# A change to a kernel

A Trainium2 kernel in raw Bass. Each change is traced through the code before it is run; then its result is given, and at the end why.

## The inputs

The reference program's inputs, by name, type and shape:

~~~text
L0_attn_hidden_states: float32 [4, 256, 512]
L0_attn_Wq: float32 [4096, 512]
L0_attn_Wk: float32 [1024, 512]
L0_attn_Wv: float32 [1024, 512]
L0_attn_Wo: float32 [512, 4096]
L0_attn_Wg: float32 [4096, 512]
L0_attn_Win: float32 [32, 512]
L0_attn_dt_bias: float32 [32]
L0_attn_A_log_bias: float32 [32]
L0_attn_gnorm_w: float32 [128]
L0_ffn_w_gate: float32 [1376, 512]
L0_ffn_w_up: float32 [1376, 512]
L0_ffn_w_down: float32 [512, 1376]
L0_c: float32 [4, 512]
L0_wmod: float32 [512, 3072]
~~~

## The kernel

This version passes the check below. Parts that the changes do not touch are left out, as marked.

~~~python
from contextlib import ExitStack
import concourse.bass as bass
from concourse import mybir
ALU = mybir.AluOpType
ACT = mybir.ActivationFunctionType
F32 = mybir.dt.float32
F32R = mybir.dt.float32r
P = 128
B, L, HID = 4, 256, 512
H, KVH, D = 32, 8, 128
CHUNK = 128
INTER = 1376
EPS = 1e-5
GRP = H // KVH
KT = HID // P
NT = B * L // P
CPB = L // CHUNK
IT = -(-INTER // P)
HALF = B * L // 2
assert CHUNK == P and D == P and CPB == 2 and HALF == 512 and GRP == 4 and NT == 8
# ... lines 21 to 31 left out
SA, CA, GA, SB, CB, GB = range(6)
# ... lines 33 to 36 left out
def three_products(pe, out, w_hi, w_lo, x_hi, x_lo, first, last):
    pe.matmul(out, w_hi, x_hi, start=first, stop=False)
    pe.matmul(out, w_hi, x_lo, start=False, stop=False)
    return pe.matmul(out, w_lo, x_hi, start=False, stop=last)
def build(nc, x_in, cT_in, wmod_in, wq_in, wg_in, wkv_in, wo_in, win_in, rows_in, gnorm_in,
          wgu_in, wd_in, cst_in, out):
    modrow = nc.dram_tensor("modrow", (2, B * HID), F32, kind="Internal").ap()
    gT_dram = nc.dram_tensor("gT_dram", (H, B * L), F32, kind="Internal").ap()
    with ExitStack() as outer:
# ... lines 46 to 51 left out
        tok = sb("tok", [P, NT, 3, H])
        modT = sb("modT", [P, 4, KT, B])
# ... lines 54 to 58 left out
        block_attention(nc, cst, x1, hT_hi, hT_lo, tok, modT, gnorm, ident, modrow, gT_dram,
                        x_in, cT_in, wmod_in, wq_in, wg_in, wkv_in, wo_in, win_in, rows_in,
                        gnorm_in, cst_in, wgu_in, norm_rows, raw_pair)
        block_ffn(nc, x1, hT_hi, hT_lo, modT, ident, modrow, wgu_in, wd_in, out, norm_rows,
                  raw_pair)
class Norm:
    def __init__(self, ctx, nc, tag, rows, x1, hT_hi, hT_lo, shift, scale, ident, banks,
                 in_place, hf, rows_given=False):
        def sb(name, shape, dt=F32):
            return ctx.enter_context(nc.sbuf_tensor(name + tag, shape, dt))
        def sem(name):
            return ctx.enter_context(nc.semaphore(name + tag))
        self.nc, self.x1, self.hT_hi, self.hT_lo = nc, x1, hT_hi, hT_lo
        self.shift, self.scale, self.ident = shift, scale, ident
# ... lines 73 to 85 left out
        self.turned = sem("turned")
# ... lines 87 to 96 left out
    def vector_var(self, dve, i):
        dve.wait_ge(self.mv_done, (i + 1) * NT // 2)
        self.nc.vector.tensor_scalar(self.var[:, self.half(i)], self.mv[:, self.half(i), 1], EPS, None,
                                     ALU.add).then_inc(self.var_done, 1)
    def scalar_rstd(self, act, i):
# ... lines 102 to 105 left out
        nc.scalar.activation(self.rstd[:, self.half(i)], var, ACT.Exp, scale=-0.5)\
# ... lines 107 to 109 left out
    def vector_normalise(self, dve, t):
        if t % (NT // 2) == 0 and not self.rows_given:
            dve.wait_ge(self.rstd_done, t // (NT // 2) + 1)
        if t >= 4 and not self.in_place:
            dve.wait_ge(self.turned, t - 3)
# ... lines 115 to 119 left out
    def tensor_turn(self, pe, t):
# ... lines 121 to 123 left out
        for k in range(KT):
            last = self.nc.tensor.transpose(self.bank(t)[:, k], self.xn_of(t)[:, k * P:(k + 1) * P],
                                            self.ident)
        last.then_inc(self.turned, 1)
    def scalar_modulate(self, act, t):
        b = t // CPB
        act.wait_ge(self.turned, t + 1)
        if t >= self.hf_slots:
            act.wait_ge(self.lo_done, t - self.hf_slots + 1)
        for k in range(KT):
            last = self.nc.scalar.activation(self.hf[:, t % self.hf_slots, k], self.bank(t)[:, k], ACT.Identity,
                                             bias=self.shift[:, k, b:b + 1],
                                             scale=self.scale[:, k, b:b + 1])
        last.then_inc(self.hf_done, 1)
# ... lines 138 to 148 left out
def block_attention(nc, cst, x1, hT_hi, hT_lo, tok, modT, gnorm, ident, modrow, gT_dram,
                    x_in, cT_in, wmod_in, wq_in, wg_in, wkv_in, wo_in, win_in, rows_in,
                    gnorm_in, cst_in, wgu_in, norm_rows, raw_pair):
    with ExitStack() as ctx:
        def sb(name, shape, dt=F32):
            return ctx.enter_context(nc.sbuf_tensor(name, shape, dt))
        def ps(name):
            return ctx.enter_context(nc.psum_tensor(name, [P, HALF], F32))
        def sem(name):
            return ctx.enter_context(nc.semaphore(name))
        wq_hi, wq_lo = (sb(n, [P, GRP, KT, D], F32R) for n in ("wq_hi", "wq_lo"))
        wg_hi, wg_lo = (sb(n, [P, GRP, KT, D], F32R) for n in ("wg_hi", "wg_lo"))
        wkv_hi, wkv_lo = (sb(n, [P, KT, 2 * D], F32R) for n in ("wkv_hi", "wkv_lo"))
        wo_hi, wo_lo = (sb(n, [P, GRP, HID], F32R) for n in ("wo_hi", "wo_lo"))
        raw_q, raw_g = sb("raw_q", [P, KT, D]), sb("raw_g", [P, KT, D])
        raw_kv, raw_o = raw_pair, sb("raw_o", [P, GRP, HID])
        qT = sb("qT", [P, 2, GRP, HALF])
        sg = sb("sg", [P, 2, GRP, HALF])
        dec = sb("dec", [P, 2, GRP, CPB, CHUNK])
        v_hi, v_lo = sb("v_hi", [P, 2, CPB, D], F32R), sb("v_lo", [P, 2, CPB, D], F32R)
        kT = sb("kT", [P, 2, CPB * CHUNK])
        qe = sb("qe", [P, 2, GRP, CHUNK])
        scal = sb("scal", [P, NT, 3, GRP])
        kr = sb("kr", [P, CPB, D])
        v = sb("v", [P, CPB, D])
        vw = sb("vw", [P, GRP, D])
        state = sb("state", [P, GRP, D])
        work = sb("work", [P, GRP, CHUNK])
        prob, z = work, work
        sq = work[:].rearrange("p h i -> p (h i)")
        prob_hi, prob_lo = (sb(n, [P, GRP, CHUNK], F32R) for n in ("prob_hi", "prob_lo"))
        sq_hi, sq_lo = sb("sq_hi", [P, HALF], F32R), sb("sq_lo", [P, HALF], F32R)
        rms = sb("rms", [P, HALF])
        z_hi, z_lo = sb("z_hi", [P, GRP, CHUNK], F32R), sb("z_lo", [P, GRP, CHUNK], F32R)
        sig = sb("sig", [P, HALF])
        q_cos, q_sin = sb("q_cos", [P, HALF]), sb("q_sin", [P, HALF])
        k_cos, k_sin = (q_cos[:, i * CPB * D:(i + 1) * CPB * D].rearrange("p (c d) -> p c d", c=CPB)
                        for i in range(2))
        prob_tail = sig[:].rearrange("p (h i) -> p h i", h=GRP)
        ones = sb("ones_r", [P, P], F32R)
        eps_col = sb("eps_col", [P, 1])
        future = sb("future", [P, CHUNK])
# ... lines 191 to 194 left out
        rows = vw[:, 1, 0:2 * H].rearrange("p (r h) -> p r h", r=2)
        rate = vw[:, 1, 2 * H:3 * H]
        cT, sig_c = (vw[:, 2, i * KT * B:(i + 1) * KT * B] for i in range(2))
        z1, za, zs, zs2, zq, gdec = (
            raw_o[:, i // 2, i % 2 * NT * H:(i % 2 + 1) * NT * H].rearrange("p (t h) -> p t h", h=H)
            for i in range(6))
        zT = gT = [sq[0:H], rms[0:H]]
        tri = state[:, 0]
        hf = dec[:, 1].rearrange("p (s h) c i -> p s (h c) i", s=2)
        wmod = {SA: qT[:, 1], CA: sg[:, 1]}
        mod_rows = sg[0:B, 0, 0:2]
        ps_rows = {SA: ps_q[0:B], CA: ps_g[0:B]}
        ps_modT = ps_o[:, 0:2 * KT * B].rearrange("p (m k b) -> p m k b", m=2, k=KT)
        ps_z, ps_glast = (ps_o[:, i * NT * H:(i + 1) * NT * H].rearrange("p (t h) -> p t h", h=H)
                          for i in range(2))
        ps_zT = ps_gT = [ps_st, ps_ss]
        wmod[GA] = raw_o
# ... lines 212 to 218 stand in the diff
        gmag = q_cos[0:B]
        ps_rows.update({GA: ps_q[0:B], GB: ps_g[0:B], SB: ps_kv[0:B], CB: ps_q[0:B]})
        ps_late_modT = ps_q[:, 0:2 * KT * B].rearrange("p (m k b) -> p m k b", m=2, k=KT)
        grow, x_again = raw_o, [qT[:, 0], sg[:, 0]]
        norm = Norm(ctx, nc, "1", norm_rows, x1, hT_hi, hT_lo, modT[:, 0], modT[:, 1], ident,
                    [ps_s, ps_y, ps_st, ps_ss], True, hf)
        norm2 = Norm(ctx, nc, "2", norm_rows, x1, None, None, None, None, None, None, True, None)
        cosT = cst[:, C_COST:C_COST + L].unsqueeze(1).broadcast_to([P, 2, L])
        sinT = cst[:, C_SINT:C_SINT + L].unsqueeze(1).broadcast_to([P, 2, L])
        cos_k = cst[:, C_COS:C_COS + L].rearrange("p (c d) -> p c d", c=CPB)
        sin_k = cst[:, C_SIN:C_SIN + L].rearrange("p (c d) -> p c d", c=CPB)
        wh_loaded = sem("wh_loaded")
# ... lines 231 to 246 left out
        ss_ready = sem("ss_ready")
# ... lines 248 to 262 left out
        expg_done = sem("expg_done")
        mask_done = sem("mask_done")
# ... lines 265 to 276 left out
        lnss_done = sem("lnss_done")
# ... lines 278 to 282 left out
        future_done = sem("future_done")
# ... lines 284 to 295 left out
        mod_turned = sem("mod_turned")
# ... lines 297 to 303 left out
        exp_done = sem("exp_done")
        cum_ready = sem("cum_ready")
        gT_ready = sem("gT_ready")
        gT_copied = sem("gT_copied")
        gT_stored = sem("gT_stored")
        gates_ready = sem("gates_ready")
        guard = sem("guard")
# ... lines 311 to 331 left out
        def scale_sum(engine, who, t):
            engine.tensor_tensor(x1[:, t], x1[:, t], grow[:, t // CPB], ALU.mult)\
                .then_inc(scaled[who], 1)
        def add_x(engine, queue, who, t, n):
            queue.wait_ge(scaled[who], n + 1)
            queue.wait_ge(xa_loaded[t // 4], 16)
            engine.tensor_tensor(x1[:, t], x1[:, t], x_again[t // 4][:, t % 4], ALU.add)\
                .then_inc(residual[who], 1)
        @block.sync
        def _(sp):
            def load_mod(m):
                if m == GB:
                    for k in range(KT):
                        sp.dma_start(wmod[m][k], wmod_in[m][:, k]).then_inc(mod_loaded[m], 16)
                else:
                    sp.dma_start(wmod[m][:], wmod_in[m]).then_inc(mod_loaded[m], 16)
# ... lines 348 to 360 left out
            def load_dec(g, b):
                bn = (b + 1) % B
                src = gT_dram[group_slice(g, b, GRP), bn * L:(bn + 1) * L]
                sp.dma_start(dec[:, bn % 2].rearrange("p h c i -> p h (c i)"),
                             src.partition_broadcast(P)).then_inc(dec_loaded, 16)
            sp.dma_start(cT, cT_in).then_inc(c_loaded, 16)
            for half, m in enumerate((SA, CA)):
                load_mod(m)
                a = half * NT // 2
                sp.dma_start(x1[:, a:a + NT // 2], x_in[a:a + NT // 2].rearrange("t p n -> p t n"))\
                    .then_inc(x_loaded[half], 16)
            load_kv(0)
            load_head(0, 0, True)
# ... lines 374 to 384 stand in the diff
                if t % 2 == 0 and next_batch:
                    sp.wait_ge(prob_done, g * 8 + (t + 1))
                    load_dec(g, t // 2)
                if next_group and t < GRP:
                    load_head(g + 1, t)
                if next_group and t == 1:
                    sp.wait_ge(wo_split, g + 2)
                    load_o(g + 1)
                if next_group and t == 2:
                    sp.wait_ge(kv_split, g + 1)
                    load_kv(g + 1)
                if not next_group and t == 1:
                    sp.wait_ge(wo_split, KVH + 1)
                    load_mod(GA)
                    load_mod(GB)
            def tail(g, t):
# ... lines 401 to 408 stand in the diff
                sp.dma_start(modrow[i].rearrange("(b n) -> b n", b=B), gates[i])\
                    .then_inc(rows_stored, 16)
            store_gate(0)
            sp.wait_ge(rows_stored, 16)
            sp.dma_start(grow[:].rearrange("p b n -> p (b n)"),
                         modrow[0].partition_broadcast(P)).then_inc(ga_loaded, 16)
            for i in range(2):
                sp.wait_ge(rows_ready, 4 + i)
                a = i * NT // 2
                sp.dma_start(x_again[i], x_in[a:a + NT // 2].rearrange("t p n -> p t n"))\
                    .then_inc(xa_loaded[i], 16)
            sp.wait_ge(rows_ready, 6)
# ... lines 421 to 425 left out
        def _(pe):
            def q_block(g, t, first=False):
# ... lines 428 to 432 left out
                for k in range(KT):
                    cut = slice(half * HALF, (half + 1) * HALF)
                    last = three_products(nc.tensor, ps_q[:], wq_hi[:, j, k], wq_lo[:, j, k],
                                          hT_hi[:, k, cut], hT_lo[:, k, cut], k == 0, k == KT - 1)
                last.then_inc(q_ready, 1)
            def g_block(g, t, k_from, k_to, first=False):
# ... lines 439 to 441 left out
                for k in range(k_from, k_to):
                    cut = slice(half * HALF, (half + 1) * HALF)
                    last = three_products(nc.tensor, ps_g[:], wg_hi[:, j, k], wg_lo[:, j, k],
                                          hT_hi[:, k, cut], hT_lo[:, k, cut], k == 0, k == KT - 1)
                if k_to == KT:
                    last.then_inc(g_ready, 1)
            def kv_batch(g, b):
# ... lines 449 to 453 left out
                for c in range(CPB):
                    cut = slice((bn * CPB + c) * P, (bn * CPB + c + 1) * P)
                    for k in range(KT):
                        last = three_products(nc.tensor, ps_kv[:, c * 2 * D:(c + 1) * 2 * D],
                                              hT_hi[:, k, cut], hT_lo[:, k, cut],
                                              wkv_hi[:, k], wkv_lo[:, k], k == 0, k == KT - 1)
                last.then_inc(kv_ready, 1)
            def k_turn(g, b):
                pe.wait_ge(kr_done, g * 4 + (b + 2))
                pe.wait_ge(v_done, g * 4 + (b + 2))
                for c in range(CPB):
                    last = nc.tensor.transpose(ps_kv[:, c * P:(c + 1) * P], kr[:, c], ident)
                last.then_inc(kt_ready, 1)
            def out_product(g, t):
# ... lines 468 to 471 left out
                for h in range(GRP):
                    last = three_products(nc.tensor, ps_o[:], z_hi[:, h], z_lo[:, h],
                                          wo_hi[:, h], wo_lo[:, h], h == 0, h == GRP - 1)
                last.then_inc(o_ready, 1)
            def weights(m, k):
                return wmod[m][k] if m == GB else wmod[m][:, k]
            def mod_row(m):
                pe.wait_ge(mod_loaded[m], 16 * KT if m == GB else 16)
                for k in range(KT):
                    last = nc.tensor.matmul(ps_rows[m], silu_c[:, k * B:(k + 1) * B], weights(m, k),
                                            start=k == 0, stop=k == KT - 1)
                last.then_inc(rows_ready, 1)
            def mod_turn(dest, source, count):
                pe.wait_ge(rows_copied, count)
                for i in range(2):
                    for k in range(KT):
                        last = nc.tensor.transpose(dest[:, i, k], source[:, i, k * P:(k + 1) * P],
                                                   ident[0:B, 0:B])
                last.then_inc(mod_turned, 1)
            def softplus_argument():
                for i in range(2):
                    for k in range(KT):
                        cut = slice(i * HALF, (i + 1) * HALF)
                        last = three_products(nc.tensor, ps_zT[i][:], win_hi[:, k], win_lo[:, k],
                                              hT_hi[:, k, cut], hT_lo[:, k, cut], k == 0, k == KT - 1)
                    last.then_inc(zT_ready, 1)
            def softplus_turn():
                for t in range(NT):
                    if t % 4 == 0:
                        pe.wait_ge(zT_copied, t // 4 + 1)
                    last = nc.tensor.transpose(ps_z[:, t], zT[t // 4][:, t % 4 * P:(t % 4 + 1) * P],
                                               ident[0:H, 0:H])
                last.then_inc(z_ready, 1)
# ... lines 505 to 519 stand in the diff
            pe.wait_ge(cst_loaded, 16)
            norm.tensor_turn(pe, 0)
            mod_turn(ps_modT, mod_rows, 2)
            for t in range(1, 6):
                norm.tensor_turn(pe, t)
            pe.wait_ge(norm.lo_done, CPB)
            kv_batch(0, -1)
            norm.tensor_turn(pe, 6)
            norm.tensor_turn(pe, 7)
            pe.wait_ge(norm.lo_done, NT // 2)
            q_block(0, -4, True)
            g_block(0, -4, 0, KT, True)
# ... lines 532 to 544 left out
            def scores(g, t):
# ... lines 546 to 548 left out
                nc.tensor.matmul(ps_s[:].rearrange("p (h i) -> p h i", h=GRP),
                                 kT[:, b % 2, c * P:(c + 1) * P], qT[:, half, :, rows_of(t)],
                                 start=True, stop=True).then_inc(s_ready, 1)
            def y_product(g, t):
                b, c = t // 2, t % 2
                if c == 1:
                    pe.wait_ge(qe_done, g * 4 + (b + 1))
                    pe.wait_ge(state_done, g * 4 + (b + 1))
                    for h in range(GRP):
# ... lines 558 to 564 left out
            def chunk_state(g, b):
                pe.wait_ge(vw_done, g * 4 + (b + 1))
                nc.tensor.matmul(ps_st[:].rearrange("p (h e) -> p h e", h=GRP), kr[:, 0],
# ... lines 568 to 592 left out
            def tail(g, t):
                b, c = t // 2, t % 2
                if t == 4:
                    scores(g, t)
                    mod_row(GA)
                    out_product(g, t)
                if c == 1:
                    pe.wait_ge(prob_done, g * 8 + (t + 1))
                y_product(g, t)
                if c == 0:
                    chunk_state(g, b)
                    scores(g, t + 1)
                if t == 4:
                    kv_batch(g, b)
                else:
# ... lines 608 to 613 stand in the diff
                if t == 5:
                    scores(g, t + 1)
                if t > 4:
# ... lines 617 to 625 stand in the diff
            out_product(KVH - 1, NT)
        @block.scalar
        def _(act):
            def swap(g, t, first=False):
                act.wait_ge(q_ready, g * 8 + (t + 5))
                if not first:
                    act.wait_ge(rope_done, g * 8 + (t + 4))
                nc.scalar.activation(q_sin[0:64], ps_q[64:128, :], ACT.Copy)
                nc.scalar.activation(q_sin[64:128], ps_q[0:64, :], ACT.Copy).then_inc(swap_done, 1)
            def exp_gate(g, t):
                act.wait_ge(g_ready, g * 8 + (t + 5))
                nc.scalar.activation(sig[:], ps_g[:], ACT.Exp, scale=-1.0).then_inc(esig_done, 1)
            def sigmoid(g, t):
# ... lines 639 to 641 left out
                nc.scalar.activation(sig[:], sig[:], ACT.Exp, scale=-1.0).then_inc(sig_done, 1)
            def exp_g(g, b):
                par = (b + 1) % 2
                act.wait_ge(dec_loaded, g * 64 + 16 * (b + 2))
                nc.scalar.activation(qe[:, par], dec[:, par, :, 1], ACT.Exp).then_inc(expg_done, 1)
            def decays(g, t):
                bn, c = t // 2 % B, t % 2
                if c == 0:
                    act.wait_ge(mask_done, g * 4 + (t // 2 + 1))
                    act.wait_ge(scal_done, g * 4 + (t // 2 + 1))
                for h in range(GRP):
                    cell = dec[:, bn % 2, h, c]
                    last = nc.scalar.activation(cell, cell, ACT.Exp,
                                                bias=scal[:, bn * CPB + c, 0, h:h + 1])
                last.then_inc(dec_done, 1)
            def copy_v(g, b):
# ... lines 658 to 660 left out
                ps_v = ps_kv[:].rearrange("p (c d) -> p c d", c=CPB)[:, :, D:2 * D]
                nc.scalar.activation(v[:], ps_v, ACT.Copy)
                nc.scalar.activation(v_hi[:, (b + 1) % 2], ps_v, ACT.Copy).then_inc(v_done, 1)
            def copy_kT(g, b):
                act.wait_ge(kt_ready, g * 4 + (b + 2))
                nc.scalar.activation(kT[:, (b + 1) % 2], ps_kv[:, 0:CPB * P], ACT.Copy)\
# ... lines 667 to 669 left out
            act.dma_start(tri, cst_in[:, C_TRI:C_END]).then_inc(small_loaded, 16)
# ... lines 671 to 674 left out
            nc.scalar.activation(sig_c, cT, ACT.Exp, scale=-1.0).then_inc(sigc_done, 1)
            norm.scalar_rstd(act, 0)
            for i, m in enumerate((SA, CA)):
                act.wait_ge(rows_ready, i + 1)
                nc.scalar.activation(mod_rows[:, i], ps_rows[m], ACT.Copy).then_inc(rows_copied, 1)
            act.wait_ge(small_loaded, 64)
            nc.scalar.activation(rate, rows[:, 1], ACT.Exp).then_inc(rate_done, 1)
            act.wait_ge(modT_done, 2)
            for t in range(NT):
                if t == 1:
                    norm.scalar_rstd(act, 1)
                norm.scalar_modulate(act, t)
            for t in range(-4, 0):
# ... lines 688 to 700 stand in the diff
                    for i in range(2):
                        act.wait_ge(zT_ready, i + 1)
                        nc.scalar.activation(zT[i], ps_zT[i][0:H], ACT.Copy).then_inc(zT_copied, 1)
                    act.wait_ge(chain, CHAIN_ABS)
                    nc.scalar.activation(za, za, ACT.Exp, scale=-1.0).then_inc(exp_done, 1)
# ... lines 706 to 713 stand in the diff
                    act.wait_ge(zlo_done, g * 8 + (t + 1))
                act.wait_ge(y_ready, g * 8 + (t + 1))
                nc.scalar.activation(sq, ps_y[:], ACT.Square).then_inc(sq_done, 1)
                nc.scalar.activation(sq_hi[:], ps_y[:], ACT.Square).then_inc(sqhi_done, 1)
            def copy_state(g, b):
                act.wait_ge(st_ready, g * 4 + (b + 1))
                nc.scalar.activation(state[:].rearrange("p h e -> p (h e)"), ps_st[:], ACT.Copy)\
                    .then_inc(state_done, 1)
            def inverse_rms(g, t):
                act.wait_ge(ss_ready, g * 8 + (t + 1))
                nc.scalar.activation(rms[:], ps_ss[:], ACT.Ln, bias=eps_col[:], scale=1.0 / D)\
                    .then_inc(lnss_done, 1)
                act.wait_ge(lnss_done, g * 8 + (t + 1))
                nc.scalar.activation(rms[:], rms[:], ACT.Exp, scale=-0.5).then_inc(rms_done, 1)
            def split_prob_hi(g, t):
                act.wait_ge(prob_done, g * 8 + (t + 1))
                nc.scalar.activation(prob_hi[:], prob[:], ACT.Copy).then_inc(phi_done, 1)
            def split_z_hi(g, t):
                act.wait_ge(z_done, g * 8 + (t + 1))
                nc.scalar.activation(z_hi[:], z[:], ACT.Copy).then_inc(zhi_done, 1)
            def step(g, t, project, next_batch, next_group):
# ... lines 735 to 742 left out
                decays(g, t + 1)
# ... lines 744 to 747 left out
                if c == 0:
                    copy_v(g, b)
                    exp_g(g, b)
            def tail(g, t):
                b, c = t // 2, t % 2
                if c == 0:
                    decays(g, t + 1)
                squares(g, t, True)
                if t == 5:
                    copy_kT(g, b)
                    decays(g, t + 1)
                if c == 0:
                    copy_state(g, b)
                if t == 4:
                    copy_v(g, b)
                    exp_g(g, b)
                inverse_rms(g, t)
# ... lines 765 to 773 stand in the diff
            norm2.scalar_rstd(act, 1)
        @block.vector
        def _(dve):
            def split_head_hi(g, j):
                dve.wait_ge(wh_loaded, g * 128 + 32 * (j + 1))
                split_hi(nc.vector, wq_hi[:, j], raw_q[:])
                split_hi(nc.vector, wg_hi[:, j], raw_g[:]).then_inc(wh_hi_done, 1)
            def split_head_lo_g(g, j):
                dve.wait_ge(wh_hi_done, g * 4 + (j + 1))
                split_lo(nc.vector, wg_lo[:, j], raw_g[:], wg_hi[:, j])
            def split_head_lo_q(g, j):
                split_lo(nc.vector, wq_lo[:, j], raw_q[:], wq_hi[:, j]).then_inc(wh_split, 1)
# ... lines 786 to 801 left out
            def copy_scalars(g, b, first=False):
                t0 = (b + 1) % B * CPB
                if first:
                    dve.wait_ge(chain, CHAIN_END)
                nc.vector.tensor_copy(scal[:, t0:t0 + CPB],
                                      tok[:, t0:t0 + CPB, :, group_slice(g, b, GRP)])\
                    .then_inc(scal_done, 1)
            def rotate_k(g, b, t=0):
                ps_k = ps_kv[:].rearrange("p (c d) -> p c d", c=CPB)
# ... lines 811 to 819 left out
                nc.vector.tensor_tensor(kr[:], k_cos, k_sin, ALU.add)\
# ... lines 821 to 828 left out
            def rotate_q_add(g, t):
# ... lines 830 to 832 left out
                nc.vector.tensor_tensor(qT[:, half, j], q_cos[:], q_sin[:], ALU.add)\
# ... lines 834 to 837 left out
            def gate(g, t):
                half, j = (t // 4 + 1) % 2, t % 4
                dve.wait_ge(sig_done, g * 8 + (t + 5))
                nc.vector.scalar_tensor_tensor(sg[:, half, j], ps_g[:], gnorm[:], sig[:],
                                               ALU.mult, ALU.mult).then_inc(sg_done, 1)
            def add_out(g, t):
                dve.wait_ge(o_ready, g * 8 + (t + 1))
                nc.vector.tensor_tensor(x1[:, (t - 1) % NT], x1[:, (t - 1) % NT], ps_o[:], ALU.add)\
                    .then_inc(sums_done, 1)
            def softplus_before_exp():
                dve.wait_ge(z_ready, 1)
                nc.vector.tensor_tensor(z1, ps_z, rows[:, 0].unsqueeze(1).broadcast_to([P, NT, H]),
                                        ALU.add).then_inc(chain, 1)
# ... lines 851 to 854 left out
            def softplus_argument_of_series():
                dve.wait_ge(exp_done, 1)
                nc.vector.tensor_scalar(zs2, za, 2.0, None, ALU.add).then_inc(chain, 1)
# ... lines 858 to 863 left out
            def softplus_series(part):
# ... lines 865 to 868 left out
                for n in range(INNER) if part == 0 else range(INNER, len(SERIES)):
                    odd = SERIES[n]
                    nc.vector.scalar_tensor_tensor(zq, zq, 1.0 / odd, zs2, ALU.add, ALU.mult)\
                        .then_inc(chain, 1)
                    dve.wait_ge(chain, CHAIN_SQUARE + 2 + n)
            def decay_rates():
                nc.vector.scalar_tensor_tensor(zq, zq, 1.0, zs, ALU.add, ALU.mult).then_inc(chain, 1)
                nc.vector.tensor_scalar(z1, z1, 0.0, None, ALU.max).then_inc(chain, 1)
                dve.wait_ge(chain, CHAIN_G - 2)
                nc.vector.scalar_tensor_tensor(tok[:, :, 1], zq, 2.0, z1, ALU.mult, ALU.add)\
# ... lines 879 to 881 left out
                nc.vector.scalar_tensor_tensor(gdec, tok[:, :, 1], -1.0,
                                               rate.unsqueeze(1).broadcast_to([P, NT, H]),
                                               ALU.mult, ALU.mult).then_inc(chain, 1)
            def chunk_end():
                dve.wait_ge(cum_ready, 1)
                dve.wait_ge(exp_done, 2)
                nc.vector.tensor_tensor(zs, ps_glast, tok[:, :, 0], ALU.add).then_inc(chain, 1)
            def state_weight():
                dve.wait_ge(exp_done, 3)
                nc.vector.tensor_tensor(tok[:, :, 2], zs, tok[:, :, 1], ALU.mult).then_inc(chain, 1)
            def guard_gate(i):
                row = ps_rows[(GA, GB)[i]]
                dve.wait_ge(rows_ready, 3 if i == 0 else 6)
                if i == 0:
                    dve.wait_ge(rope_done, H * 2)
                else:
                    dve.wait_ge(guard, GUARD_END)
                nc.vector.tensor_scalar(gmag, row, -1.0, None, ALU.mult).then_inc(guard, 1)
                dve.wait_ge(guard, GUARD_END * i + 1)
                nc.vector.tensor_tensor(gmag, gmag, row, ALU.max)
                nc.vector.tensor_scalar(gates[i], row, 0.0, 2.0, ALU.is_ge, ALU.mult).then_inc(guard, 1)
                dve.wait_ge(guard, GUARD_END * i + 2)
                nc.vector.tensor_scalar(gates[i], gates[i], -1.0, None, ALU.add).then_inc(guard, 1)
                dve.wait_ge(guard, GUARD_END * i + 3)
                nc.vector.scalar_tensor_tensor(gates[i], gmag, 0.25, gates[i], ALU.max, ALU.mult)\
                    .then_inc(guard, 1)
            dve.wait_ge(sigc_done, 1)
            nc.vector.tensor_scalar(sig_c, sig_c, 1.0, None, ALU.add).then_inc(siluc_done, 1)
# ... lines 910 to 916 left out
            norm.vector_var(dve, 0)
# ... lines 918 to 922 left out
            dve.wait_ge(mod_turned, 1)
            nc.vector.tensor_copy(modT[:, 0], ps_modT[:, 0]).then_inc(modT_done, 1)
            nc.vector.tensor_scalar(modT[:, 1], ps_modT[:, 1], 1.0, None, ALU.add).then_inc(modT_done, 1)
            norm.vector_stats(dve, 6)
            norm.vector_stats(dve, 7)
            norm.vector_var(dve, 1)
# ... lines 929 to 942 left out
                    dve.wait_ge(small_loaded, 64)
                    split_hi(nc.vector, win_hi, win).then_inc(win_split, 1)
                    dve.wait_ge(win_split, 1)
                    split_lo(nc.vector, win_lo, win, win_hi).then_inc(win_split, 1)
            dve.wait_ge(tables_loaded, 16)
            dve.wait_ge(win_split, 2)
            rotate_k(0, -1)
            for t in range(-4, 0):
                rotate_q_cos(0, t)
                if t == -4:
                    rotate_q_add(0, t)
                    split_head(0, 1)
# ... lines 955 to 960 stand in the diff
                if t == -3:
                    softplus_series(0)
                if t < -1:
                    gate(0, t)
                if t == -4:
                    split_head(0, 2)
                    softplus_before_exp()
                if t == -3:
                    softplus_series(1)
                    decay_rates()
# ... lines 971 to 978 stand in the diff
                early = tail and t > 4
                dest = prob_tail if tail else prob
                if early:
                    dve.wait_ge(plo_done, g * 8 + t)
                elif tail:
                    dve.wait_ge(sg_done, g * 8 + 8)
                else:
                    dve.wait_ge(zlo_done, g * 8 + (t + 1))
                dve.wait_ge(s_ready, g * 8 + (t + 1))
                dve.wait_ge(dec_done, g * 8 + (t + 1))
                for h in range(GRP):
                    last = nc.vector.scalar_tensor_tensor(
                        dest[:, h], ps_s[:, h * P:(h + 1) * P], scal[:, t, 1, h:h + 1],
                        dec[:, b % 2, h, c], ALU.mult, ALU.mult)
                last.then_inc(prob_done, 1)
# ... lines 994 to 1000 left out
            def gated_y(g, t):
# ... lines 1002 to 1006 left out
                nc.vector.tensor_tensor(z[:], ps_y[:].rearrange("p (h i) -> p h i", h=GRP),
                                        sg[:, half, :, rows_of(t)], ALU.mult).then_inc(zz_done, 1)
            def normed_z(g, t):
                dve.wait_ge(zz_done, g * 8 + (t + 1))
                dve.wait_ge(rms_done, g * 8 + (t + 1))
                nc.vector.tensor_tensor(z[:], z[:], rms[:].rearrange("p (h i) -> p h i", h=GRP),
# ... lines 1013 to 1016 left out
            def step(g, t, project, next_batch, next_group):
                b, c = t // 2, t % 2
                heads, keys = next_group and 1 <= t <= GRP, next_group and t == GRP + 1
# ... lines 1020 to 1036 left out
                if c == 0:
                    copy_scalars(g, b)
# ... lines 1039 to 1047 left out
            def tail(g, t):
                b, c = t // 2, t % 2
                if t == 4:
                    gate(g, t - 1)
                    probabilities(g, t, True)
                    split_prob_lo(g, t, True)
                    add_out(g, t)
                    guard_gate(0)
                gated_y(g, t)
                if t == 4:
                    copy_scalars(g, b)
                if t < NT - 1 and t != 5:
                    probabilities(g, t + 1, True)
                    split_prob_lo(g, t + 1, True)
                if t == 4:
# ... lines 1063 to 1071 stand in the diff
                split_z_lo(g, t)
                if t == 5:
                    probabilities(g, t + 1, True)
                    split_prob_lo(g, t + 1, True)
                if t == 6:
# ... lines 1077 to 1084 stand in the diff
                else:
                    dve.wait_ge(residual[1], tile - POOL_TILES + 1)
# ... lines 1087 to 1102 stand in the diff
                cells = dec[:, (b + 1) % 2].rearrange("p h c i -> p (h c) i")
                pool.wait_ge(expg_done, g * 4 + (b + 2))
                nc.gpsimd.tensor_tensor(cells, cells,
                                        future[:].unsqueeze(1).broadcast_to([P, GRP * CPB, CHUNK]),
                                        ALU.add).then_inc(mask_done, 1)
            def rotate_q_sin(g, t):
                pool.wait_ge(swap_done, g * 8 + (t + 5))
                q2 = q_sin[:].rearrange("p (b i) -> p b i", b=2)
                nc.gpsimd.tensor_tensor(q2, q2, sinT, ALU.mult).then_inc(qsin_done, 1)
            def weigh_v(g, b):
                bn = (b + 1) % B
                pool.wait_ge(v_done, g * 4 + (b + 2))
                split_lo(nc.gpsimd, v_lo[:, bn % 2], v[:], v_hi[:, bn % 2]).then_inc(vlo_done, 1)
                pool.wait_ge(scal_done, g * 4 + (b + 2))
                nc.gpsimd.tensor_tensor(
                    vw[:], v[:, 0].unsqueeze(1).broadcast_to([P, GRP, D]),
                    scal[:, bn * CPB, 2].unsqueeze(2).broadcast_to([P, GRP, D]), ALU.mult)\
                    .then_inc(vw_done, 1)
            def weigh_q(g, b):
                bn = (b + 1) % B
                pool.wait_ge(rope_done, g * 8 + (4 * ((b + 1) // 2) + 4))
                at = (bn % 2 * CPB + 1) * P
                nc.gpsimd.tensor_tensor(qe[:, bn % 2], qe[:, bn % 2], qT[:, bn // 2, :, at:at + P],
                                        ALU.mult).then_inc(qe_done, 1)
            nc.gpsimd.memset(eps_col[:], EPS)
            nc.gpsimd.memset(future[:], 0.0).then_inc(future_done, 1)
            nc.gpsimd.memset(ones[:].bitcast(F32), 1.0).then_inc(ones_done, 1)
            nc.gpsimd.memset(wo_hi[:].bitcast(F32), 0.0)
            nc.gpsimd.memset(wo_lo[:].bitcast(F32), 0.0).then_inc(wo_split, 1)
            nc.gpsimd.memset(z_hi[:].bitcast(F32), 0.0).then_inc(zhi_done, 1)
            nc.gpsimd.memset(z_lo[:].bitcast(F32), 0.0).then_inc(zlo_done, 1)
            pool.wait_ge(future_done, 1)
            nc.gpsimd.affine_select(out=future[:], in_=future[:], compare_op=ALU.is_ge, fill=MASKED,
                                    base=0, pattern=[[1, CHUNK]], channel_multiplier=-1)\
                .then_inc(future_done, 1)
            for t in range(NT):
                norm.pool_split_lo(pool, t)
            pool.wait_ge(tables_loaded, 16)
            for t in range(-4, 0):
                rotate_q_sin(0, t)
# ... lines 1143 to 1150 stand in the diff
                b, c = t // 2, t % 2
                if project:
                    rotate_q_sin(g, t)
                if c == 1 and next_batch:
                    weigh_v(g, b)
                    weigh_q(g, b)
                if c == 0 and next_batch:
                    mask(g, b)
            def tail(g, t):
                if t < NT - 2:
                    step(g, t, False, True, False)
            groups(pool, step, tail)
# ... lines 1163 to 1175 left out
def block_ffn(nc, x1, hT_hi, hT_lo, modT, ident, modrow, wgu_in, wd_in, out, norm_rows,
              raw_pair):
    with ExitStack() as both:
# ... lines 1179 to 1189 left out
        with ExitStack() as ctx:
            def sb(name, shape, dt=F32):
                return ctx.enter_context(nc.sbuf_tensor(name, shape, dt))
            def sem(name):
                return ctx.enter_context(nc.semaphore(name))
# ... lines 1195 to 1197 left out
            norm = Norm(ctx, nc, "2b", norm_rows, x1, hT_hi, hT_lo, modT[:, 2], modT[:, 3], ident,
                        [ctx.enter_context(nc.psum_tensor(f"ps_ln{i}", [P, HID], F32))
                         for i in range(4)], False, sb("hf", [P, 3, KT, P]), True)
            ps_g = [ctx.enter_context(nc.psum_tensor(f"ps_fg{i}", [P, HALF], F32)) for i in range(2)]
# ... lines 1202 to 1225 left out
            def _(sp):
# ... lines 1227 to 1239 left out
                for i, dest in enumerate((raw_gu, raw_pair)):
# ... lines 1241 to 1246 left out
            def _(pe):
                for t in range(NT - 2):
                    norm.tensor_turn(pe, t)
                def product(bank, s, half, u, done):
                    for k in range(KT):
                        cut = slice(half * HALF, (half + 1) * HALF)
                        cols = slice(u * P, (u + 1) * P)
                        last = three_products(nc.tensor, bank[:], w_hi[:, s, k, cols],
                                              w_lo[:, s, k, cols], hT_hi[:, k, cut],
                                              hT_lo[:, k, cut], k == 0, k == KT - 1)
                    last.then_inc(done, 1)
# ... lines 1258 to 1271 left out
            def _(act):
                for t in range(NT):
                    norm.scalar_modulate(act, t)
                def step(i, per, k, prefetch, next_split):
                    for half in range(2):
# ... lines 1277 to 1283 left out
                        nc.scalar.activation(
                            a_hi[:, bass.ds(i * per + k, 1), half * HALF:(half + 1) * HALF],
                            prod[:, half].unsqueeze(1), ACT.Copy).then_inc(ahi_done, 1)
                inner_tiles(act, step)
            @block.vector
            def _(dve):
# ... lines 1290 to 1304 left out
                def step(i, per, k, prefetch, next_split):
                    if next_split:
                        split_w(i, per, k + 1)
                    for half in range(2):
# ... lines 1309 to 1315 left out
                        split_lo(nc.vector, a_lo[:, bass.ds(i * per + k, 1), cut],
                                 prod[:, half].unsqueeze(1),
# ... lines 1318 to 1323 left out
        with ExitStack() as ctx:
            def sb(name, shape, dt=F32):
                return ctx.enter_context(nc.sbuf_tensor(name, shape, dt))
            def sem(name):
                return ctx.enter_context(nc.semaphore(name))
# ... lines 1329 to 1333 left out
            ps_d = [ctx.enter_context(nc.psum_tensor(f"ps_d{i}", [P, HID], F32)) for i in range(2)]
# ... lines 1335 to 1356 left out
            def _(act):
                for k in range(1, IT):
# ... lines 1359 to 1362 left out
                    nc.scalar.activation(d_hi(k), raw_tile(k), ACT.Copy).then_inc(dhi_done, 1)
            @block.vector
            def _(dve):
# ... lines 1366 to 1369 left out
                for t in range(NT):
# ... lines 1371 to 1373 left out
                    nc.vector.tensor_tensor(res[:, t % 2], ps_d[t % 2][:], grow[:, t // CPB], ALU.mult)\
                        .then_inc(res_scaled, 1)
                    dve.wait_ge(res_scaled, t + 1)
                    nc.vector.tensor_tensor(res[:, t % 2], res[:, t % 2], x1[:, t], ALU.add)\
                        .then_inc(res_done, 1)
            @block.tensor
            def _(pe):
                def product(t, k):
                    cut = slice(t * P, (t + 1) * P)
                    last = three_products(nc.tensor, ps_d[t % 2][:], a_hi[:, k, cut], a_lo[:, k, cut],
                                          d_hi(k), d_lo(k), k == 0, k == IT - 1)
                    if k == IT - 1:
                        last.then_inc(down_ready, 1)
# ... lines 1387 to 1404 left out
def constants():
# ... lines 1406 to 1415 left out
    cst[:, C_COS:C_COS + L] = cos.reshape(CPB, P, D).transpose(1, 0, 2).reshape(P, L)
    cst[:, C_SIN:C_SIN + L] = sin.reshape(CPB, P, D).transpose(1, 0, 2).reshape(P, L)
    return cst
def kernel(L0_attn_hidden_states, L0_attn_Wq, L0_attn_Wk, L0_attn_Wv, L0_attn_Wo, L0_attn_Wg,
# ... lines 1420 to 1432 left out
    arrays = {
# ... lines 1434 to 1439 left out
        "wo_in": f(L0_attn_Wo).reshape(HID, KVH, GRP, D).transpose(1, 3, 2, 0),
        "win_in": np.pad(f(L0_attn_Win).reshape(H, KT, P).transpose(2, 1, 0),
                         ((0, 0), (0, 0), (0, P - H))),
# ... lines 1443 to 1456 left out
~~~

## The check

Each version is built for the chip and then run in the instruction-level simulator with its race detector on. The run must end, and the outputs must be finite and agree with the reference within bounds. A version can fail by a data race, a semaphore race, a deadlock, NaN or inf, wrong values, a read of memory that it has not written, or a refusal by the build. The simulator fills memory that was never written with NaN and refuses most reads of bytes that still belong to an earlier tile.

## Change 1, to the kernel above

~~~diff
--- before.py
+++ after.py
@@ -212,7 +212,7 @@
         wmod[GB] = [raw_kv[:, 0:2].rearrange("p k d -> p (k d)"),
                     raw_kv[:, 2:4].rearrange("p k d -> p (k d)"),
                     raw_q[:].rearrange("p k d -> p (k d)"), raw_g[:].rearrange("p k d -> p (k d)")]
-        wmod[SB], wmod[CB] = qT[:, 0], sg[:, 0]
+        wmod[CB], wmod[SB] = qT[:, 0], sg[:, 0]
         late_rows = dec[0:B, 0].rearrange("p h c i -> p (h c i)")\
             .rearrange("p (m n) -> p m n", m=2)
         gates = [q_sin[0:B], tok[0:B].rearrange("p t r h -> p (t r h)")[:, 0:HID]]
@@ -374,11 +374,12 @@
             sp.dma_start(cst[:, C_COST:C_TRI], cst_in[:, C_COST:C_TRI]).then_inc(tables_loaded, 16)
             for j in range(1, GRP):
                 load_head(0, j)
-            sp.wait_ge(gT_copied, 2)
             for i in range(2):
+                sp.wait_ge(gT_copied, i + 1)
                 sp.dma_start(gT_dram[:, i * HALF:(i + 1) * HALF], gT[i]).then_inc(gT_stored, 16)
-            sp.wait_ge(gT_stored, 32)
-            load_dec(0, -1)
+                sp.wait_ge(gT_stored, 16 * (i + 1))
+                if i == 0:
+                    load_dec(0, -1)
             sp.wait_ge(chain, CHAIN_END)
             load_o(0)
             def step(g, t, project, next_batch, next_group):
@@ -401,8 +402,8 @@
                 if t == 4:
                     step(g, t, False, True, False)
                     sp.wait_ge(zz_done, g * 8 + 4)
+                    load_mod(CB)
                     load_mod(SB)
-                    load_mod(CB)
             groups(sp, step, tail)
             def store_gate(i):
                 sp.wait_ge(guard, GUARD_END * (i + 1))
@@ -505,15 +506,16 @@
             def cumulative():
                 pe.wait_ge(chain, CHAIN_G)
                 pe.wait_ge(small_loaded, 64)
+                def turned(i):
+                    for t in range(4 * i, 4 * i + 4):
+                        last = nc.tensor.matmul(ps_gT[i][0:H, t % 4 * P:(t % 4 + 1) * P], gdec[:, t],
+                                                tri, start=True, stop=True)
+                    last.then_inc(gT_ready, 1)
+                turned(0)
                 nc.tensor.matmul(ps_z, tri, gdec, start=True, stop=True)
                 nc.tensor.matmul(ps_glast, ones[:].bitcast(F32), gdec, start=True, stop=True)\
                     .then_inc(cum_ready, 1)
-                for t in range(NT):
-                    i, col = t // 4, t % 4 * P
-                    last = nc.tensor.matmul(ps_gT[i][0:H, col:col + P], gdec[:, t], tri,
-                                            start=True, stop=True)
-                    if t % 4 == 3:
-                        last.then_inc(gT_ready, 1)
+                turned(1)
             pe.wait_ge(siluc_done, 3)
             mod_row(SA)
             mod_row(CA)
@@ -608,6 +610,8 @@
                     pe.wait_ge(lnss_done, g * 8 + t)
                 if t == 5:
                     k_turn(g, b)
+                    pe.wait_ge(guard, 2)
+                    mod_row(CB)
                 if t == 7:
                     mod_row(GB)
                 square_sum(g, t)
@@ -617,9 +621,6 @@
                     out_product(g, t)
                 if t == 5:
                     mod_row(SB)
-                if t == 6:
-                    pe.wait_ge(guard, 2)
-                    mod_row(CB)
                 if t == 7:
                     mod_turn(ps_late_modT, late_rows, 4)
             groups(pe, step, tail)
@@ -688,13 +689,19 @@
                 if t == -4:
                     copy_v(0, -1)
                 swap(0, t, t == -4)
+                if t == -1:
+                    exp_g(0, -1)
                 exp_gate(0, t)
                 if t == -2:
-                    act.wait_ge(cum_ready, 1)
-                    nc.scalar.activation(tok[:, :, 0], ps_z, ACT.Copy, scale=-1.0).then_inc(exp_done, 1)
                     for i in range(2):
                         act.wait_ge(gT_ready, i + 1)
                         nc.scalar.activation(gT[i], ps_gT[i][0:H], ACT.Copy).then_inc(gT_copied, 1)
+                        if i == 0:
+                            act.wait_ge(cum_ready, 1)
+                            nc.scalar.activation(tok[:, :, 0], ps_z, ACT.Copy, scale=-1.0)\
+                                .then_inc(exp_done, 1)
+                if t == -1:
+                    decays(0, 0)
                 sigmoid(0, t)
                 if t == -4:
                     copy_kT(0, -1)
@@ -706,8 +713,7 @@
                 if t == -2:
                     act.wait_ge(chain, CHAIN_DIFF)
                     nc.scalar.activation(zs, zs, ACT.Exp).then_inc(exp_done, 1)
-            exp_g(0, -1)
-            decays(0, 0)
+            act.wait_ge(gT_stored, 32)
             act.wait_ge(ones_done, 1)
             def squares(g, t, tail=False):
                 if tail:
@@ -765,9 +771,9 @@
                 act.wait_ge(o_ready, g * 8 + (t + 1))
                 split_z_hi(g, t)
                 if t == 6:
-                    for i, m in enumerate((SB, CB)):
+                    for i, m in enumerate((CB, SB)):
                         act.wait_ge(rows_ready, 4 + i)
-                        nc.scalar.activation(late_rows[:, i], ps_rows[m], ACT.Copy)\
+                        nc.scalar.activation(late_rows[:, 1 - i], ps_rows[m], ACT.Copy)\
                             .then_inc(rows_copied, 1)
             groups(act, step, tail)
             norm2.scalar_rstd(act, 0)
@@ -955,6 +961,15 @@
                 if t == -3:
                     softplus_argument_of_series()
                     rotate_q_add(0, t)
+                if t == -1:
+                    dve.wait_ge(expg_done, 1)
+                    dve.wait_ge(future_done, 2)
+                    cells = dec[:, 0].rearrange("p h c i -> p (h c) i")
+                    nc.vector.tensor_tensor(cells, cells,
+                                            future[:].unsqueeze(1).broadcast_to([P, GRP * CPB, CHUNK]),
+                                            ALU.add).then_inc(mask_done, 1)
+                    state_weight()
+                    copy_scalars(0, -1, True)
                 if t >= -2:
                     rotate_q_add(0, t)
                 cap(0, t)
@@ -971,8 +986,6 @@
                     split_head(0, 3)
                 if t == -2:
                     chunk_end()
-            state_weight()
-            copy_scalars(0, -1, True)
             dve.wait_ge(zeros_done, 1)
             def probabilities(g, t, tail=False):
                 b, c = t // 2, t % 2
@@ -1063,9 +1076,7 @@
                     dve.wait_ge(guard, GUARD_END)
                     rotate_k(g, b, t)
                 if t == 7:
-                    stats_of(3)
-                    norm2.vector_var(dve, 0)
-                    stats_of(4)
+                    guard_gate(1)
                 normed_z(g, t)
                 if t > 4:
                     add_out(g, t)
@@ -1077,8 +1088,10 @@
                     for tile in range(3):
                         stats_of(tile)
                 if t == 7:
+                    stats_of(3)
+                    norm2.vector_var(dve, 0)
+                    stats_of(4)
                     stats_of(5)
-                    guard_gate(1)
             def stats_of(tile):
                 if tile < POOL_TILES:
                     dve.wait_ge(residual[0], tile + 1)
@@ -1087,16 +1100,16 @@
                 norm2.vector_stats(dve, tile)
             groups(dve, step, tail)
             dve.wait_ge(ga_loaded, 16)
+            dve.wait_ge(mod_turned, 2)
+            nc.vector.tensor_copy(modT[:, 2], ps_late_modT[:, 0])
+            nc.vector.tensor_scalar(modT[:, 3], ps_late_modT[:, 1], 1.0, None, ALU.add)
+            stats_of(NT - 2)
             add_out(KVH - 1, NT)
             dve.wait_ge(sums_done, KVH * NT + 1)
             scale_sum(nc.vector, 1, NT - 1)
             add_x(nc.vector, dve, 1, NT - 1, 0)
-            stats_of(NT - 2)
             stats_of(NT - 1)
             norm2.vector_var(dve, 1)
-            dve.wait_ge(mod_turned, 2)
-            nc.vector.tensor_copy(modT[:, 2], ps_late_modT[:, 0])
-            nc.vector.tensor_scalar(modT[:, 3], ps_late_modT[:, 1], 1.0, None, ALU.add)
         @block.gpsimd
         def _(pool):
             def mask(g, b):
@@ -1143,8 +1156,6 @@
                 if t == -4:
                     pool.wait_ge(norm.turned, NT)
                     nc.gpsimd.memset(x1[:], 0.0).then_inc(zeros_done, 1)
-            pool.wait_ge(future_done, 2)
-            mask(0, -1)
             weigh_v(0, -1)
             weigh_q(0, -1)
             def step(g, t, project, next_batch, next_group):
~~~

### Trace

1. Hunks in order.
- `wmod[CB], wmod[SB]`: the SBUF homes of two late weight sets swap (`qT[:, 0]`, `sg[:, 0]`).
- sync prologue: each `gT` half is stored after its own `gT_copied`; `load_dec(0, -1)` goes between the two stores.
- sync tail: CB is loaded before SB.
- `cumulative`: `turned(0)`, then `ps_z`/`ps_glast`, then `turned(1)`.
- tensor tail: `mod_row(CB)` moves from t=6 to t=5, after `k_turn`.
- scalar prologue: copies reordered; `exp_g(0,-1)` and `decays(0,0)` enter t=-1; a wait on `gT_stored` 32 follows the loop.
- scalar tail: rows copied CB, SB into index `1 - i`.
- vector prologue: first mask, `state_weight`, `copy_scalars` enter t=-1.
- vector tail: `guard_gate(1)` goes before `normed_z(7)`, statistics after; at the end modT and `stats_of(6)` go before `add_out(8)`.
- gpsimd: `mask(0,-1)` and its `future_done` wait are removed.

2. Late rows. `rows_ready` counts SA 1, CA 2, GA 3, CB 4, SB 5, GB 6. Scalar at t=6 reads `ps_rows[CB]` (ps_q) at 4 into `late_rows[:, 1]` and `ps_rows[SB]` (ps_kv) at 5 into `late_rows[:, 0]`. `mod_turn` therefore still sees shift in 0 and scale in 1. Sync overwrites `qT[:, 0]` with `x_again[0]` at `rows_ready` 4, which is now CB, whose weights are there; `sg[:, 0]` waits for 5, which is SB. The swap of homes and the swap of order agree.

3. Does CB at t=5 overwrite ps_q while GA's row is still read? `guard_gate(0)` reads the row in the -1 multiply, the max, and the `is_ge` that makes guard 2. `pe.wait_ge(guard, 2)` precedes `mod_row(CB)`; the Trainium skill's PSUM page calls the VectorE queue strict FIFO, and the last row reader carries the increment. The later `guard` steps read only gmag and gates. Does GB then overwrite CB before it is copied? `ps_rows` gives `GB: ps_g[0:B]`, another bank. The late transpose into ps_q waits for `rows_copied` 4, so both copies are over.

4. Can that earlier wait hang? `guard_gate(0)` stands in vector tail 4 after `add_out(g, 4)`, which needs the tensor queue's `out_product(g, 4)` and GA, both in tensor tail 4. Nothing there needs tensor tail 5. CB's load needs `prob_done` for t=4 and `zz_done` g*8+4; both come from earlier work. It closes.

5. First-half store. gT[0] is `sq[0:H]`, gT[1] is `rms[0:H]`. Trip i=0: `gT_copied` 1, store columns 0:512, wait 16, then `load_dec(0,-1)` with bn=0 reads columns 0:256. All of them lie in the first half. Trip i=1: `gT_copied` 2, store columns 512:1024, wait 32. The DMA page warns about two transfers in flight on one semaphore; here the second starts only after 16, so 16 has one meaning. Batch 1's load also reads the first half; batches 2 and 3 are loaded in `step`, after 32.

6. Who may overwrite the sources early? `probabilities(0, 0)` writes prob, the same bytes as sq, after `dec_done` 1. That follows `dec_loaded` 16, which follows `gT_stored` 16, so gT[0] has left. gT[1] in rms could still be leaving; rms is written by `inverse_rms`, behind the new `act.wait_ge(gT_stored, 32)`. `load_o(0)` overwrites gdec in raw_o; it is after `gT_copied` 2, hence after `turned(1)`, and after CHAIN_END.

7. `cumulative` against scalar. `gT_ready` 1, then `cum_ready` 1, then `gT_ready` 2; scalar waits in exactly that order. `ps_gT[0]` is ps_st, `ps_z`/`ps_glast` are in ps_o, `ps_gT[1]` is ps_ss. Scalar reads ps_st while the array writes ps_o or ps_ss: different banks. `exp_done` stays za 1, tok 2, zs 3, and `chunk_end` waits for 2.

8. Handshake at t=-1. Scalar: swap, `exp_g` (dec_loaded 16, expg_done 1), `exp_gate`, `decays(0,0)` (mask_done 1, scal_done 1). Vector: `rotate_q_cos(0, -1)`, wait expg_done 1, mask add, `state_weight` (exp_done 3), `copy_scalars` (CHAIN_END). exp_done 3 comes at the end of scalar trip -2, from `chunk_end` at the end of vector trip -2. `swap(0,-1)` needs rope_done 3, given by `rotate_q_add(0,-2)`. No printed wait goes backwards. `rotate_q_cos`, `cap` and parts of `sigmoid` are left out; `cap` follows the new block, and `sigmoid` follows `decays`, so their printed order makes no cycle.

9. The mask on VectorE: `cells` is dec[:, 0] as [128, 8, 128] fp32 in SBUF, `future` broadcast likewise; legal operands. dec was read by `exp_g` before expg_done 1, and `future_done` 2 covers the select. dec[:, 1] holds hf and is untouched.

10. Is `mask_done` now a semaphore race, with two engines incrementing? The first increment is VectorE's. GpSimd's first is `mask(0, 0)`, behind `expg_done` 2, issued by scalar after its wait for `mask_done` 1. The increments are chained.

11. The removed block took GpSimd's waits for `expg_done` 1 and `future_done` 2. `weigh_q(0,-1)` reads `qe[:, 0]`, written by scalar's `exp_g`. `weigh_v(0,-1)` before it waits for `scal_done` 1, which VectorE gives after its own wait for expg_done 1; the write is ordered. `mask(0, 0)` reading `future` is covered through the chain of step 10, which contains VectorE's wait for `future_done` 2.

12. Does `guard_gate(1)` before `normed_z(7)` block what it awaits? `rows_ready` 6 is GB, in tensor tail 7 after `y_product` and the `lnss_done` g*8+7 wait, before `square_sum(7)`. It needs nothing from `normed_z(7)`. gmag lies in q_cos, last used by the t=4 `rotate_k`, and `gates[1]` lies in tok, last read by the t=4 `copy_scalars`; VectorE's wait in `normed_z(5)` for the `zz_done` of `gated_y(5)`, issued after both, covers them.

13. Final vector order. `mod_turn` is issued at t=7 in the tensor tail, before the final `out_product`, so mod_turned 2 needs no later vector work. `stats_of(6)` now precedes `add_out(…, 8)`. The vector adds only tile 7 with n=0, which suits POOL_TILES 7, so tile 6 is GpSimd's. Its sum comes from `add_out(7)`, sums_done 64; 65 belongs to tile 7. GpSimd's own wait lines are left out; the printed count makes 64 enough. Statistics 3 to 5 after `split_z_lo` keep their order, with var(0) after four.

14. Weighing: no fault stands. The riskiest new access is GpSimd's read of `qe[:, 0]` in `weigh_q(0,-1)` after its own wait went; `pool.wait_ge(scal_done, …)` with VectorE's `dve.wait_ge(expg_done, 1)` closes it. The remainder is the unseen GpSimd wait for tile 6. The forecast is a pass.

Verdict before the run: it passes the check (chance of passing: 83 in 100).

### Result

The version passed the check.

## Why change 1 passed

A near version failed with a data race:

~~~text
RaceCondition: Single-core race (core 0)
WRITE(rms) without proper synchronization with prior op READ(rms) that updates gT_stored to 32, but this WRITE only waited on gT_stored >= 16. The prior op is SDMA packets on HWDGE queue of SP (qSPDynamicHW) engines 0,1,2,3,4,5,6,7,8,9,10,11,12,13,14,15 (#17 on engine 0).
Prior Instruction I-75 :  SP DMACopy wait:S[gT_copied]>=2 out=[dt.float32@gT_dram_set+512:[[1024, 32], [1, 512]]] in=[dt.float32@rms_set:[[512, 32], [1, 512]]] queue=qSPDynamicHW mode=Copy oob_is_err=True cce_op=AluOpType.bypass single_packet=False ant_dge_precooked=True  update:S[gT_stored]+=16
[cut]
~~~

From that version to this one:

~~~diff
--- before.py
+++ after.py
@@ -714,4 +714,5 @@
                     act.wait_ge(chain, CHAIN_DIFF)
                     nc.scalar.activation(zs, zs, ACT.Exp).then_inc(exp_done, 1)
+            act.wait_ge(gT_stored, 32)
             act.wait_ge(ones_done, 1)
             def squares(g, t, tail=False):
~~~

The place where this could most easily break is the source of the second gate store. `gT[1]` is `rms[0:H]`. Before the change, sync waited for `gT_stored` 32 and only then issued `load_dec(0, -1)`. Scalar's `dec_loaded` wait in `exp_g` therefore also implied that both stores had finished.

Now the load follows the first store, so `dec_loaded` 16 implies only `gT_stored` 16. The store out of `rms` may still be reading when the first `inverse_rms` writes `rms[:]`.

The near version shows exactly this. I-75, the copy from `rms_set` to `gT_dram_set+512`, raises `gT_stored` to 32, while the write of `rms` had waited on 16 only. The printed part does not name the writer; it is likely the `Ln` activation in `inverse_rms`, the first of the two later writes of `rms` that are printed, both in that function. The one added line, `act.wait_ge(gT_stored, 32)`, stands on scalar's queue before the groups begin and restores the order.

`gT[0]`, in `sq`, needs only 16, which the load still implies.

The deciding rule is in the code and the message: a compute engine's write must be ordered after the end of the DMA that reads its bytes, here by a wait for the full count, `gT_stored` 32. The DMA page of the Trainium skill agrees that only the full increment means a transfer is finished.

On a chip. No chip run of this version is shown, and a pass in the simulator leaves that open.

The trace in hindsight. The forecast was right. Step 6 decided it: it separates the two sources, covers `sq` by 16 and `rms` by "the new `act.wait_ge(gT_stored, 32)`", the line whose absence gave the near version's race. The recounted values hold: `rows_ready` CB 4, SB 5, GB 6; `guard` 2 at the `is_ge`; `rope_done` 3 for `swap(0, -1)`; `sums_done` 64 after `add_out` for t=7 and 65 for the last. Step 8 rested partly on left-out lines of `rotate_q_cos`, `cap` and `sigmoid`, step 13 on GpSimd's left-out wait for tile 6; the pass settles both for the simulator."}

To carry over. When a load is moved ahead of the second of two stores counted on one semaphore, check every later writer of the second store's source buffer: one that was ordered only through that load must now be ordered behind the full count in another way, as by the wait added here.
